# A change to a kernel

A Trainium2 kernel in Tile for eight cores. Each change is traced through the code before it is run; then its result is given, and at the end why.

## The inputs

From the reference program:

~~~python
kernel_name = 'mk_prb_d2_jaxref_r8_f9c1cd'
~~~

The reference program's inputs, by name, type and shape, before any split over the cores:

~~~text
L0_attn_x: bfloat16 [32, 256, 128]
L0_attn_Wq: bfloat16 [128, 128]
L0_attn_bq: bfloat16 [128]
L0_attn_Wdown: bfloat16 [128, 32]
L0_attn_bdown: bfloat16 [32]
L0_attn_Wup: bfloat16 [32, 256]
L0_attn_bup: bfloat16 [256]
L0_attn_Wout: bfloat16 [128, 128]
L0_attn_bout: bfloat16 [128]
L0_ffn_W_gate: bfloat16 [128, 8]
L0_ffn_W_in: bfloat16 [8, 128, 512]
L0_ffn_b_in: bfloat16 [8, 512]
L0_ffn_W_out: bfloat16 [8, 512, 128]
L0_ffn_b_out: bfloat16 [8, 128]
L1_attn_W_in: bfloat16 [128, 384]
L1_attn_b_in: bfloat16 [384]
L1_attn_k0: bfloat16 [1, 128, 128]
L1_attn_k1: bfloat16 [1, 128, 128]
L1_attn_gamma: bfloat16 [128]
L1_attn_beta: bfloat16 [128]
L1_attn_W_out: bfloat16 [128, 128]
L1_attn_b_out: bfloat16 [128]
L1_ffn_gate_w: bfloat16 [8, 128]
L1_ffn_w1: bfloat16 [8, 128, 512]
L1_ffn_b1: bfloat16 [8, 512]
L1_ffn_w2: bfloat16 [8, 512, 128]
L1_ffn_b2: bfloat16 [8, 128]
~~~

## The kernel

This version passes the check below.

~~~python
import numpy as np
import ml_dtypes
import concourse.bass as bass
import concourse.tile as tile
from concourse import mybir
F32 = mybir.dt.float32
BF = mybir.dt.bfloat16
ACT = mybir.ActivationFunctionType
ALU = mybir.AluOpType
AX = mybir.AxisListType
P = 128
NT = 8
NE = 8
EPS = 1e-5
def input_shard_spec():
    return {"L0_attn_x": (("core_a", "core_b", "hbm"), None, None)}
def _dft_tables():
    n = 512
    t = np.arange(256)[:, None].astype(np.float64)
    f = np.arange(256)[None, :].astype(np.float64)
    ang = 2 * np.pi * t * f / n
    fa = np.cos(ang)
    fb = -np.sin(ang)
    fb[:, 0] = (-1.0) ** np.arange(256)
    fwd = np.concatenate([fa, fb], axis=1)
    ia = 2.0 / n * np.cos(ang)
    ia[:, 0] = 1.0 / n
    ib = -2.0 / n * np.sin(ang)
    ib[:, 0] = ((-1.0) ** np.arange(256)) / n
    inv = np.concatenate([ia, ib], axis=1).T
    return fwd.astype(ml_dtypes.bfloat16), np.ascontiguousarray(inv).astype(ml_dtypes.bfloat16)
def kernel(tc: tile.TileContext, ins: dict, outs: list) -> None:
    nc = tc.nc
    fwd_np, inv_np = _dft_tables()
    fwd_d = nc.inline_tensor(fwd_np, name="dftfwd")
    inv_d = nc.inline_tensor(inv_np, name="dftinv")
    ident_d = nc.inline_tensor(np.eye(P, dtype=np.float32), name="identf")
    hs_np = np.zeros((P, 16), np.float32)
    hs_np[np.arange(P), np.arange(P) // 8] = 1.0
    hsum_d = nc.inline_tensor(hs_np.astype(ml_dtypes.bfloat16), name="hsum")
    identb_d = nc.inline_tensor(np.eye(P).astype(ml_dtypes.bfloat16), name="identb")
    kd2 = nc.dram_tensor("kd2", [2, 256, 512], BF)
    vd2 = nc.dram_tensor("vd2", [2, 256, 512], BF)
    atd = nc.dram_tensor("atd", [2, 256, 512], BF)
    from contextlib import ExitStack
    with ExitStack() as ctx:
        const = ctx.enter_context(tc.tile_pool(name="const", bufs=1))
        work = ctx.enter_context(tc.tile_pool(name="work", bufs=2))
        big = ctx.enter_context(tc.tile_pool(name="big", bufs=1))
        hpool = ctx.enter_context(tc.tile_pool(name="hp", bufs=3))
        pup = ctx.enter_context(tc.tile_pool(name="pup", bufs=3, space=bass.MemoryType.PSUM))
        pdn = ctx.enter_context(tc.tile_pool(name="pdn", bufs=2, space=bass.MemoryType.PSUM))
        pms = ctx.enter_context(tc.tile_pool(name="pms", bufs=3, space=bass.MemoryType.PSUM))
        x_sb = const.tile([P, NT, P], BF, name="x_sb")
        xr = ins["L0_attn_x"][:, :, :].rearrange("b (k p) d -> p (b k) d", p=P)
        nc.sync.dma_start(out=x_sb[:, 0:4], in_=xr[:, 0:4])
        nc.scalar.dma_start(out=x_sb[:, 4:8], in_=xr[:, 4:8])
        identf = const.tile([P, P], F32, name="identf_s")
        nc.sync.dma_start(out=identf[:], in_=ident_d[:, :])
        identb = const.tile([P, P], BF, name="identb_s")
        nc.scalar.dma_start(out=identb[:], in_=identb_d[:, :])
        NR = 78
        rows = const.tile([NR, P], BF, name="rows")
        nc.vector.memset(rows[:], 0.0)
        nc.sync.dma_start(out=rows[0:32], in_=ins["L0_ffn_b_in"][:, :].rearrange("e (c p) -> (e c) p", p=P))
        nc.sync.dma_start(out=rows[32:64], in_=ins["L1_ffn_b1"][:, :].rearrange("e (c p) -> (e c) p", p=P))
        nc.sync.dma_start(out=rows[64:72], in_=ins["L1_ffn_gate_w"][:, :])
        nc.scalar.dma_start(out=rows[72:73], in_=ins["L0_attn_bq"][None, :])
        bupv = ins["L0_attn_bup"][:].rearrange("(h two d) -> two h d", two=2, d=8)
        nc.scalar.dma_start(out=rows[73:74].rearrange("o (h d) -> o h d", d=8), in_=bupv[0:1])
        nc.scalar.dma_start(out=rows[74:75].rearrange("o (h d) -> o h d", d=8), in_=bupv[1:2])
        nc.scalar.dma_start(out=rows[75:76], in_=ins["L1_attn_gamma"][None, :])
        nc.scalar.dma_start(out=rows[76:77], in_=ins["L1_attn_beta"][None, :])
        nc.scalar.dma_start(out=rows[77:78, 0:32], in_=ins["L0_attn_bdown"][None, :])
        wq = const.tile([P, P], BF, name="wq")
        nc.sync.dma_start(out=wq[:], in_=ins["L0_attn_Wq"][:, :])
        wdn = const.tile([P, 32], BF, name="wdn")
        nc.sync.dma_start(out=wdn[:], in_=ins["L0_attn_Wdown"][:, :])
        wup = const.tile([32, 256], BF, name="wup")
        nc.sync.dma_start(out=wup[:], in_=ins["L0_attn_Wup"][:, :])
        wg0 = const.tile([P, NE], BF, name="wg0")
        nc.sync.dma_start(out=wg0[:], in_=ins["L0_ffn_W_gate"][:, :])
        wout = const.tile([P, P], BF, name="wout")
        nc.sync.dma_start(out=wout[:], in_=ins["L0_attn_Wout"][:, :])
        hsum = const.tile([P, 16], BF, name="hsum_s")
        nc.sync.dma_start(out=hsum[:], in_=hsum_d[:, :])
        win0 = const.tile([P, NE, 512], BF, name="win0")
        wou0 = const.tile([P, NE, 4, P], BF, name="wou0")
        for q in range(4):
            sl = slice(2 * q, 2 * q + 2)
            nc.sync.dma_start(out=win0[:, sl], in_=ins["L0_ffn_W_in"][sl].rearrange("e d m -> d e m"))
            nc.scalar.dma_start(out=wou0[:, sl], in_=ins["L0_ffn_W_out"][sl].rearrange("e (c p) d -> p e c d", p=P))
        bo0 = const.tile([9, P], BF, name="bo0")
        nc.sync.dma_start(out=bo0[0:8], in_=ins["L0_ffn_b_out"][:, :])
        nc.sync.dma_start(out=bo0[8:9], in_=ins["L0_attn_bout"][None, :])
        bo1 = const.tile([9, P], BF, name="bo1")
        nc.sync.dma_start(out=bo1[0:8], in_=ins["L1_ffn_b2"][:, :])
        nc.sync.dma_start(out=bo1[8:9], in_=ins["L1_attn_b_out"][None, :])
        fwd = const.tile([P, 2, 512], BF, name="fwd")
        nc.sync.dma_start(out=fwd[:], in_=fwd_d[:, :].rearrange("(k p) f -> p k f", p=P))
        inv = const.tile([P, 4, 256], BF, name="inv")
        nc.sync.dma_start(out=inv[:], in_=inv_d[:, :].rearrange("(k p) t -> p k t", p=P))
        kk = const.tile([P, 2, P], BF, name="kk")
        nc.sync.dma_start(out=kk[:, 0], in_=ins["L1_attn_k0"][0])
        nc.sync.dma_start(out=kk[:, 1], in_=ins["L1_attn_k1"][0])
        wi1 = const.tile([P, 384], BF, name="wi1")
        nc.sync.dma_start(out=wi1[:], in_=ins["L1_attn_W_in"][:, :])
        bi1 = const.tile([1, 384], BF, name="bi1")
        nc.sync.dma_start(out=bi1[:], in_=ins["L1_attn_b_in"][None, :])
        wo1 = const.tile([P, P], BF, name="wo1")
        nc.sync.dma_start(out=wo1[:], in_=ins["L1_attn_W_out"][:, :])
        win1 = const.tile([P, NE, 512], BF, name="win1")
        wou1 = const.tile([P, NE, 4, P], BF, name="wou1")
        for q in range(4):
            sl = slice(2 * q, 2 * q + 2)
            nc.sync.dma_start(out=win1[:, sl], in_=ins["L1_ffn_w1"][sl].rearrange("e d m -> d e m"))
            nc.sync.dma_start(out=wou1[:, sl], in_=ins["L1_ffn_w2"][sl].rearrange("e (c p) d -> p e c d", p=P))
        ones = const.tile([1, P], BF, name="ones")
        nc.vector.memset(ones[:], 1.0)
        negh = const.tile([P, NT], F32, name="negh")
        nc.gpsimd.memset(negh[:], -0.5)
        def psm(shape, dt=F32):
            return pms.tile(shape, dt, tag="ms", name="ms")
        def rstd(var_ap, n, tag):
            r = work.tile([P, n], F32, tag="rstd" + tag, name="rstd")
            ve = work.tile([P, n], F32, tag="ve" + tag, name="ve")
            nc.vector.tensor_scalar(ve[:], var_ap, EPS, None, ALU.add)
            nc.gpsimd.tensor_tensor(r[:], ve[:], negh[:, 0:n], ALU.pow)
            return r
        def layernorm(src, tag):
            st = work.tile([P, 4, 6], F32, tag="st" + tag, name="st")
            mv = work.tile([P, 4, 2], F32, tag="mv" + tag, name="mv")
            for t in range(4):
                nc.vector.bn_stats(st[:, t], src[:, t])
                nc.vector.bn_aggr(mv[:, t], st[:, t])
            r = rstd(mv[:, :, 1], 4, tag)
            xn = big.tile([P, 4, P], F32, tag="xn" + tag, name="xn", bufs=2)
            for t in range(4):
                nc.vector.tensor_scalar(xn[:, t], src[:, t], mv[:, t, 0:1], r[:, t:t + 1], ALU.subtract, ALU.mult)
            return xn, mv, r
        def transpose_hilo(xn, tag):
            pt = psm([P, 4, P])
            for t in range(4):
                nc.tensor.transpose(pt[:, t], xn[:, t], identf[:])
            hi = big.tile([P, 4 * P], BF, tag="hi" + tag, name="hi", bufs=2)
            lo = big.tile([P, 4 * P], BF, tag="lo" + tag, name="lo", bufs=2)
            nc.scalar.copy(hi[:], pt[:].rearrange("p a b -> p (a b)"))
            nc.vector.tensor_tensor(lo[:], pt[:].rearrange("p a b -> p (a b)"), hi[:], ALU.subtract)
            return hi, lo
        def gate(hi, lo, wg, tag):
            pl = psm([P, 4, NE])
            for t in range(4):
                sl = slice(t * P, (t + 1) * P)
                nc.tensor.matmul(pl[:, t], hi[:, sl], wg, start=True, stop=False)
                nc.tensor.matmul(pl[:, t], lo[:, sl], wg, start=False, stop=True)
            lg = work.tile([P, 4, NE], F32, tag="lg" + tag, name="lg")
            nc.vector.tensor_copy(lg[:], pl[:])
            m8 = work.tile([P, 4, 8], F32, tag="m8" + tag, name="m8")
            for t in range(4):
                nc.vector.max(m8[:, t], lg[:, t])
            df = work.tile([P, 4], F32, tag="df" + tag, name="df")
            nc.vector.tensor_tensor(df[:], m8[:, :, 0], m8[:, :, 1], ALU.subtract)
            th = work.tile([P, 4], F32, tag="th" + tag, name="th")
            nc.scalar.activation(th[:], df[:], ACT.Tanh, scale=0.5)
            w2 = work.tile([P, 4], F32, tag="w2" + tag, name="w2")
            nc.vector.tensor_scalar(w2[:], th[:], -0.5, 0.5, ALU.mult, ALU.add)
            eq = work.tile([P, 4, NE], F32, tag="eq" + tag, name="eq")
            ge = work.tile([P, 4, NE], F32, tag="ge" + tag, name="ge")
            b8 = lambda ap: ap.unsqueeze(2).to_broadcast([P, 4, NE])
            nc.vector.tensor_tensor(eq[:], lg[:], b8(m8[:, :, 0]), ALU.is_equal)
            nc.vector.tensor_tensor(ge[:], lg[:], b8(m8[:, :, 1]), ALU.is_ge)
            nc.vector.tensor_tensor(eq[:], eq[:], b8(th[:]), ALU.mult)
            nc.vector.tensor_tensor(ge[:], ge[:], b8(w2[:]), ALU.mult)
            c = work.tile([P, 4, 9], F32, tag="c" + tag, name="c")
            nc.vector.memset(c[:, :, 8:9], 1.0)
            nc.vector.tensor_tensor(c[:, :, 0:8], eq[:], ge[:], ALU.add)
            pc = psm([9, 4, P])
            for t in range(4):
                nc.tensor.transpose(pc[:, t], c[:, t], identf[:])
            cT = work.tile([9, 4 * P], BF, tag="cT" + tag, name="cT")
            nc.scalar.copy(cT[:], pc[:].rearrange("p a b -> p (a b)"))
            return c, cT
        def moe(hi, c, win, wou, bcol, acc, init):
            for e in range(NE):
                h = hpool.tile([P, 4, 512], BF, tag="h", name="h")
                for ch in range(4):
                    pu = pup.tile([P, 512], F32, tag="up", name="pu")
                    nc.tensor.matmul(pu[:], win[:, e, ch * P:(ch + 1) * P], hi[:], start=True, stop=True)
                    col = bcol + e * 4 + ch
                    nc.scalar.activation(h[:, ch], pu[:], ACT.Gelu, bias=cols[:, col:col + 1])
                py = pdn.tile([P, 4, P], F32, tag="dn", name="py")
                for t in range(4):
                    for ch in range(4):
                        nc.tensor.matmul(py[:, t], h[:, ch, t * P:(t + 1) * P], wou[:, e, ch], start=(ch == 0), stop=(ch == 3))
                for t in range(4):
                    nc.vector.scalar_tensor_tensor(acc[:, t], py[:, t], c[:, t, e:e + 1], (init if e == 0 else acc)[:, t], ALU.mult, ALU.add)
        pr = psm([P, NR], BF)
        nc.tensor.transpose(pr[:], rows[:], identb[0:NR, 0:NR])
        cols = const.tile([P, NR], F32, name="cols")
        nc.vector.tensor_copy(cols[:], pr[:])
        wg1 = const.tile([P, NE], BF, name="wg1")
        nc.vector.tensor_copy(wg1[:], pr[:, 64:72])
        beta_b = const.tile([P, 1], BF, name="beta_b")
        nc.vector.tensor_copy(beta_b[:], pr[:, 76:77])
        wupk = const.tile([32, 2, P], BF, name="wupk")
        wupr = wup[:].rearrange("l (h two d) -> l two h d", two=2, d=8)
        for i in range(2):
            nc.vector.tensor_copy(wupk[:, i].rearrange("l (h d) -> l h d", d=8), wupr[:, i])
        L0 = []
        for hf in range(2):
            xh = x_sb[:, 4 * hf:4 * hf + 4]
            xn, mv, r = layernorm(xh, "a")
            hi, lo = transpose_hilo(xn, "a")
            c, cT = gate(hi, lo, wg0[:], "a")
            pq = psm([P, 512])
            nc.tensor.matmul(pq[:], wq[:], hi[:], start=True, stop=True)
            qT = work.tile([P, 512], BF, tag="qT", name="qT")
            nc.scalar.activation(qT[:], pq[:], ACT.Identity, bias=cols[:, 72:73])
            pl = psm([32, 512])
            nc.tensor.matmul(pl[:], wdn[:], hi[:], start=True, stop=True)
            latT = work.tile([32, 512], BF, tag="latT", name="latT")
            nc.scalar.activation(latT[:], pl[:], ACT.Identity, bias=cols[0:32, 77:78])
            kvs = []
            for i, dd in ((0, kd2), (1, vd2)):
                pk = psm([P, 512])
                nc.tensor.matmul(pk[:], wupk[:, i], latT[:], start=True, stop=True)
                kT = work.tile([P, 512], BF, tag="kT%d" % i, name="kT")
                nc.scalar.activation(kT[:], pk[:], ACT.Identity, bias=cols[:, 73 + i:74 + i])
                nc.sync.dma_start(out=dd[hf, 0:128], in_=kT[:])
                nc.sync.dma_start(out=dd[hf, 128:256], in_=kT[:])
                ks = big.tile([P, 16, 512], BF, tag="ks%d" % i, name="ks")
                for s4 in range(4):
                    base = dd[hf, 32 * s4:32 * s4 + 128]
                    src = bass.AP(base.tensor, base.offset, [[512, P], [8 * 512, 4], [1, 512]])
                    nc.sync.dma_start(out=ks[:, 4 * s4:4 * s4 + 4], in_=src)
                kvs.append(ks)
            ks, vs = kvs
            for s4 in range(4):
                sl = slice(4 * s4, 4 * s4 + 4)
                nc.vector.tensor_tensor(ks[:, sl], ks[:, sl], qT[:].unsqueeze(1).to_broadcast([P, 4, 512]), ALU.mult)
            att = big.tile([P, 4, 16, 16], BF, tag="att", name="att")
            attT = big.tile([P, 2, 512], BF, tag="attT", name="attT")
            for t2 in range(2):
                ps = psm([P, 2, 16, 16])
                for tt in range(2):
                    t = 2 * t2 + tt
                    for s in range(16):
                        nc.tensor.matmul(ps[:, tt, s], ks[:, s, t * P:(t + 1) * P], hsum[:], start=True, stop=True)
                mx = work.tile([P, 2, 16], F32, tag="mx", name="mx")
                nc.vector.tensor_reduce(mx[:], ps[:].rearrange("p t s h -> p t h s"), AX.X, ALU.max)
                sc = work.tile([P, 2, 16, 16], F32, tag="sc", name="sc")
                for tt in range(2):
                    nc.vector.tensor_tensor(sc[:, tt], ps[:, tt], mx[:, tt].unsqueeze(1).to_broadcast([P, 16, 16]), ALU.subtract)
                ex = work.tile([P, 2, 16, 16], BF, tag="ex", name="ex")
                nc.scalar.activation(ex[:], sc[:], ACT.Exp, scale=float(1.0 / np.sqrt(8.0)))
                sm = work.tile([P, 2, 16], F32, tag="sm", name="sm")
                nc.vector.tensor_reduce(sm[:], ex[:].rearrange("p t s h -> p t h s"), AX.X, ALU.add)
                rc = work.tile([P, 2, 16], F32, tag="rc", name="rc")
                nc.vector.reciprocal(rc[:], sm[:])
                rb = work.tile([P, 2, 16], BF, tag="rb", name="rb")
                nc.vector.tensor_copy(rb[:], rc[:])
                for tt in range(2):
                    nc.vector.tensor_tensor(att[:, 2 * t2 + tt], ex[:, tt], rb[:, tt].unsqueeze(1).to_broadcast([P, 16, 16]), ALU.mult)
            for g in range(2):
                pt = psm([P, 4, P], BF)
                for t in range(4):
                    nc.tensor.transpose(pt[:, t], att[:, t, 8 * g:8 * g + 8].rearrange("p s h -> p (s h)"), identb[:])
                nc.scalar.copy(attT[:, g], pt[:].rearrange("p a b -> p (a b)"))
                nc.sync.dma_start(out=atd[hf, 128 * g:128 * g + 128], in_=attT[:, g])
            for s in range(16):
                ab = work.tile([P, 512], BF, tag="ab", name="ab", bufs=4)
                base = atd[hf, 16 * s:16 * s + 16]
                src = bass.AP(base.tensor, base.offset, [[512, 16], [0, 8], [1, 512]])
                nc.sync.dma_start(out=ab[:], in_=src)
                nc.vector.tensor_tensor(vs[:, s], vs[:, s], ab[:], ALU.mult)
            pa = psm([P, 4, P])
            for t in range(4):
                sl = slice(t * P, (t + 1) * P)
                nc.tensor.matmul(pa[:, t], cT[:, sl], bo0[:], start=True, stop=False)
                for s in range(16):
                    nc.tensor.matmul(pa[:, t], vs[:, s, sl], wout[:], start=False, stop=(s == 15))
            acc = big.tile([P, 4, P], F32, tag="acc0", name="acc0", bufs=2)
            accA = big.tile([P, 4, P], F32, tag="accA", name="accA", bufs=2)
            nc.vector.tensor_tensor(accA[:], pa[:], xh, ALU.add)
            moe(hi, c, win0, wou0, 0, acc, accA)
            L0.append(acc)
        wig = const.tile([P, 384], BF, name="wig")
        nc.vector.tensor_scalar(wig[:], wi1[:], cols[:, 75:76], None, ALU.mult)
        pb = psm([1, 384])
        nc.tensor.matmul(pb[:], beta_b[:], wi1[:], start=True, stop=True)
        brow = const.tile([1, 384], BF, name="brow")
        nc.vector.tensor_tensor(brow[:], pb[:], bi1[:], ALU.add)
        pbb = psm([P, 384])
        nc.tensor.matmul(pbb[:], ones[:], brow[:], start=True, stop=True)
        bb = const.tile([P, 384], F32, name="bb")
        nc.scalar.copy(bb[:], pbb[:])
        CT = const.tile([P, 2, 4, 2, P], BF, name="CT")
        for i in range(2):
            pk = psm([P, P], BF)
            nc.tensor.transpose(pk[:], kk[:, i], identb[:])
            kT_ = work.tile([P, P], BF, tag="kTt", name="kTt")
            nc.scalar.copy(kT_[:], pk[:])
            pf = psm([P, 4, P])
            for m in range(4):
                nc.tensor.matmul(pf[:, m], fwd[:, 0, m * P:(m + 1) * P], kT_[:], start=True, stop=True)
            nc.scalar.copy(CT[:, i, 0], pf[:, 0:2])
            nc.scalar.copy(CT[:, i, 3], pf[:, 0:2])
            nc.scalar.copy(CT[:, i, 2], pf[:, 2:4])
            nc.vector.tensor_scalar(CT[:, i, 1], pf[:, 2:4], -1.0, None, ALU.mult)
            nc.vector.tensor_copy(CT[0:1, i, 3, 0], pf[0:1, 2])
            nc.vector.memset(CT[0:1, i, 1, 0], 0.0)
            nc.vector.memset(CT[0:1, i, 2, 0], 0.0)
        def conv(src, i):
            ab = work.tile([P, 4, 256], BF, tag="cab", name="cab")
            for m2 in range(2):
                pf = psm([P, 2, 256])
                for mm in range(2):
                    m = 2 * m2 + mm
                    for k in range(2):
                        nc.tensor.matmul(pf[:, mm], fwd[:, k, m * P:(m + 1) * P], src[:, k], start=(k == 0), stop=(k == 1))
                nc.scalar.copy(ab[:, 2 * m2:2 * m2 + 2], pf[:])
            y = work.tile([P, 4, 256], BF, tag="cy", name="cy")
            t1 = work.tile([P, 2, 256], BF, tag="ct1", name="ct1")
            v4 = lambda ap: ap.rearrange("p k (b d) -> p k b d", b=2)
            cb = lambda j: CT[:, i, j].unsqueeze(2).to_broadcast([P, 2, 2, P])
            for o, (ja, jb) in enumerate(((0, 1), (2, 3))):
                yo = y[:, 2 * o:2 * o + 2]
                nc.vector.tensor_tensor(v4(yo), v4(ab[:, 0:2]), cb(ja), ALU.mult)
                nc.vector.tensor_tensor(v4(t1[:]), v4(ab[:, 2:4]), cb(jb), ALU.mult)
                nc.vector.tensor_tensor(yo, yo, t1[:], ALU.add)
            po = psm([P, 2, 256])
            for k in range(2):
                for m in range(4):
                    nc.tensor.matmul(po[:, k], inv[:, m, k * P:(k + 1) * P], y[:, m], start=(m == 0), stop=(m == 3))
            return po
        every = const.tile([P, 8, 2 * 512], BF, name="every")
        mine = const.tile([P, 2 * 512], BF, name="mine")
        for hf in range(2):
            x1 = L0[hf]
            xn, mv, r1 = layernorm(x1, "b")
            hi, lo = transpose_hilo(xn, "b")
            c, cT = gate(hi, lo, wg1[:], "b")
            v2 = work.tile([P, 4], F32, tag="v2", name="v2")
            nc.vector.tensor_tensor(v2[:], r1[:], r1[:], ALU.mult)
            nc.vector.tensor_tensor(v2[:], v2[:], mv[:, :, 1], ALU.mult)
            r2 = rstd(v2[:], 4, "b2")
            pj = big.tile([P, 3, 2, 2, P], BF, tag="pj", name="pj")
            for t in range(4):
                pp = psm([P, 384])
                nc.tensor.matmul(pp[:], hi[:, t * P:(t + 1) * P], wig[:], start=True, stop=True)
                nc.vector.scalar_tensor_tensor(pj[:, :, t % 2, t // 2], pp[:].rearrange("p (w d) -> p w d", w=3), r2[:, t:t + 1], bb[:].rearrange("p (w d) -> p w d", w=3), ALU.mult, ALU.add)
            f2 = lambda w: pj[:, w].rearrange("p k b d -> p k (b d)")
            y1 = conv(f2(0), 0)
            z1 = work.tile([P, 2, 256], BF, tag="z1", name="z1")
            nc.vector.tensor_tensor(z1[:], y1[:], f2(1), ALU.mult)
            y2 = conv(z1[:], 1)
            z2 = work.tile([P, 2, 256], BF, tag="z2", name="z2")
            nc.vector.tensor_tensor(z2[:], y2[:], f2(2), ALU.mult)
            pz = psm([P, 4, P], BF)
            for t in range(4):
                nc.tensor.transpose(pz[:, t], z2[:, t % 2, (t // 2) * P:(t // 2 + 1) * P], identb[:])
            zT = work.tile([P, 512], BF, tag="zT", name="zT")
            nc.scalar.copy(zT[:], pz[:].rearrange("p a b -> p (a b)"))
            pa = psm([P, 4, P])
            for t in range(4):
                sl = slice(t * P, (t + 1) * P)
                nc.tensor.matmul(pa[:, t], cT[:, sl], bo1[:], start=True, stop=False)
                nc.tensor.matmul(pa[:, t], zT[:, sl], wo1[:], start=False, stop=True)
            acc = big.tile([P, 4, P], F32, tag="acc1", name="acc1", bufs=2)
            xs = big.tile([P, 4, P], F32, tag="xs", name="xs")
            nc.gpsimd.tensor_tensor(xs[:], x1[:], xn[:], ALU.add)
            accB = big.tile([P, 4, P], F32, tag="accB", name="accB")
            nc.vector.tensor_tensor(accB[:], pa[:], xs[:], ALU.add)
            moe(hi, c, win1, wou1, 32, acc, accB)
            nc.vector.tensor_copy(mine[:, hf * 512:(hf + 1) * 512], acc[:].rearrange("p a b -> p (a b)"))
        with tc.collective(replica_groups=[list(range(8))], shared_outs=[every[:]], sems=1) as cc:
            (recv,) = cc.sems
            cc.remote_dma_broadcast_einops(every[:], mine[:], remote_sem=recv, repeat="R p f -> S p R f")
            cc.wait_inc(recv, 16, acquire=[every[:]])
        ov = outs[0][:, :, :].rearrange("(r b) (k p) d -> p r (b k) d", r=8, p=P)
        for r in range(8):
            eng = nc.sync if r % 2 == 0 else nc.scalar
            eng.dma_start(out=ov[:, r], in_=every[:, r].rearrange("p (t d) -> p t d", d=P))
~~~

## The check

Each version is built for the chip and then run in the instruction-level simulator with its race detector on. The run must end, and the outputs must be finite and agree with the reference within bounds. A version can fail by a data race, a semaphore race, a deadlock, NaN or inf, wrong values, a read of memory that it has not written, or a refusal by the build. The simulator fills memory that was never written with NaN and refuses most reads of bytes that still belong to an earlier tile. Tile gives a tile its slot at its first write; tiles of one tag take their slots in the order in which the code first writes them, while other ready work may be reordered; a deadlock over slots is found when the kernel is built.

## Change 1, to the kernel above

~~~diff
--- before.py
+++ after.py
@@ -1,5 +1,6 @@
+from contextlib import ExitStack
+import ml_dtypes
 import numpy as np
-import ml_dtypes
 import concourse.bass as bass
 import concourse.tile as tile
 from concourse import mybir
@@ -19,30 +20,30 @@
     t = np.arange(256)[:, None].astype(np.float64)
     f = np.arange(256)[None, :].astype(np.float64)
     ang = 2 * np.pi * t * f / n
+    alt = (-1.0) ** np.arange(256)
     fa = np.cos(ang)
     fb = -np.sin(ang)
-    fb[:, 0] = (-1.0) ** np.arange(256)
+    fb[:, 0] = alt
     fwd = np.concatenate([fa, fb], axis=1)
     ia = 2.0 / n * np.cos(ang)
     ia[:, 0] = 1.0 / n
     ib = -2.0 / n * np.sin(ang)
-    ib[:, 0] = ((-1.0) ** np.arange(256)) / n
+    ib[:, 0] = alt / n
     inv = np.concatenate([ia, ib], axis=1).T
-    return fwd.astype(ml_dtypes.bfloat16), np.ascontiguousarray(inv).astype(ml_dtypes.bfloat16)
+    fwd2 = fwd.reshape(128, 2, 512)
+    fwdk = fwd[:128].reshape(128, 1, 512)
+    inv2 = inv.reshape(4, 128, 128, 2).transpose(1, 0, 3, 2)
+    return (
+        np.concatenate([fwd2.reshape(128, -1), fwdk.reshape(128, -1), inv2.reshape(128, -1)], axis=1)
+        .astype(ml_dtypes.bfloat16)
+    )
 def kernel(tc: tile.TileContext, ins: dict, outs: list) -> None:
     nc = tc.nc
-    fwd_np, inv_np = _dft_tables()
-    fwd_d = nc.inline_tensor(fwd_np, name="dftfwd")
-    inv_d = nc.inline_tensor(inv_np, name="dftinv")
-    ident_d = nc.inline_tensor(np.eye(P, dtype=np.float32), name="identf")
+    dft_d = nc.inline_tensor(_dft_tables(), name="dfttab")
     hs_np = np.zeros((P, 16), np.float32)
     hs_np[np.arange(P), np.arange(P) // 8] = 1.0
-    hsum_d = nc.inline_tensor(hs_np.astype(ml_dtypes.bfloat16), name="hsum")
-    identb_d = nc.inline_tensor(np.eye(P).astype(ml_dtypes.bfloat16), name="identb")
-    kd2 = nc.dram_tensor("kd2", [2, 256, 512], BF)
-    vd2 = nc.dram_tensor("vd2", [2, 256, 512], BF)
-    atd = nc.dram_tensor("atd", [2, 256, 512], BF)
-    from contextlib import ExitStack
+    cst_d = nc.inline_tensor(np.concatenate([np.eye(P), hs_np], axis=1).astype(ml_dtypes.bfloat16), name="csttab")
+    kd = nc.dram_tensor("kd", [2, P, 512], BF)
     with ExitStack() as ctx:
         const = ctx.enter_context(tc.tile_pool(name="const", bufs=1))
         work = ctx.enter_context(tc.tile_pool(name="work", bufs=2))
@@ -52,69 +53,78 @@
         pdn = ctx.enter_context(tc.tile_pool(name="pdn", bufs=2, space=bass.MemoryType.PSUM))
         pms = ctx.enter_context(tc.tile_pool(name="pms", bufs=3, space=bass.MemoryType.PSUM))
         x_sb = const.tile([P, NT, P], BF, name="x_sb")
-        xr = ins["L0_attn_x"][:, :, :].rearrange("b (k p) d -> p (b k) d", p=P)
-        nc.sync.dma_start(out=x_sb[:, 0:4], in_=xr[:, 0:4])
-        nc.scalar.dma_start(out=x_sb[:, 4:8], in_=xr[:, 4:8])
-        identf = const.tile([P, P], F32, name="identf_s")
-        nc.sync.dma_start(out=identf[:], in_=ident_d[:, :])
-        identb = const.tile([P, P], BF, name="identb_s")
-        nc.scalar.dma_start(out=identb[:], in_=identb_d[:, :])
-        NR = 78
+        xr = ins["L0_attn_x"][:, :, :].rearrange("b (p k) d -> p b (k d)", k=2)
+        xsv = x_sb[:].rearrange("p (b k) d -> p b (k d)", k=2)
+        nc.sync.dma_start(out=xsv[:, 0:2], in_=xr[:, 0:2])
+        cst = const.tile([P, P + 16], BF, name="cst")
+        nc.scalar.dma_start(out=cst[:], in_=cst_d[:, :])
+        identb = cst[:, 0:P]
+        hsum = cst[:, P:P + 16]
+        wg0 = const.tile([P, NE], BF, name="wg0")
+        wq = const.tile([P, P], BF, name="wq")
+        wdn = const.tile([P, 32], BF, name="wdn")
+        wup = const.tile([32, 256], BF, name="wup")
+        wout = const.tile([P, P], BF, name="wout")
+        win0 = const.tile([P, NE, 512], BF, name="win0")
+        wou0 = const.tile([P, NE, 4, P], BF, name="wou0")
+        win1 = const.tile([P, NE, 512], BF, name="win1")
+        wou1 = const.tile([P, NE, 4, P], BF, name="wou1")
+        def load_experts(eng, lo, hi, win, wou, wi_d, wo_d):
+            eng.dma_start(out=win[:, lo:hi], in_=wi_d[lo:hi].rearrange("e d m -> d e m"))
+            eng.dma_start(
+                out=wou[:, lo:hi].rearrange("p e c d -> p e (c d)"),
+                in_=wo_d[lo:hi].rearrange("e (p c) d -> p e (c d)", c=4),
+            )
+        brw = const.tile([16, 512], BF, name="brw")
+        NR = 13
         rows = const.tile([NR, P], BF, name="rows")
         nc.vector.memset(rows[:], 0.0)
-        nc.sync.dma_start(out=rows[0:32], in_=ins["L0_ffn_b_in"][:, :].rearrange("e (c p) -> (e c) p", p=P))
-        nc.sync.dma_start(out=rows[32:64], in_=ins["L1_ffn_b1"][:, :].rearrange("e (c p) -> (e c) p", p=P))
-        nc.sync.dma_start(out=rows[64:72], in_=ins["L1_ffn_gate_w"][:, :])
-        nc.scalar.dma_start(out=rows[72:73], in_=ins["L0_attn_bq"][None, :])
+        nc.scalar.dma_start(out=brw[0:8], in_=ins["L0_ffn_b_in"][:, :])
+        load_experts(nc.scalar, 0, 1, win0, wou0, ins["L0_ffn_W_in"], ins["L0_ffn_W_out"])
+        nc.sync.dma_start(out=wdn[:], in_=ins["L0_attn_Wdown"][:, :])
+        nc.sync.dma_start(out=wup[:], in_=ins["L0_attn_Wup"][:, :])
         bupv = ins["L0_attn_bup"][:].rearrange("(h two d) -> two h d", two=2, d=8)
-        nc.scalar.dma_start(out=rows[73:74].rearrange("o (h d) -> o h d", d=8), in_=bupv[0:1])
-        nc.scalar.dma_start(out=rows[74:75].rearrange("o (h d) -> o h d", d=8), in_=bupv[1:2])
-        nc.scalar.dma_start(out=rows[75:76], in_=ins["L1_attn_gamma"][None, :])
-        nc.scalar.dma_start(out=rows[76:77], in_=ins["L1_attn_beta"][None, :])
-        nc.scalar.dma_start(out=rows[77:78, 0:32], in_=ins["L0_attn_bdown"][None, :])
-        wq = const.tile([P, P], BF, name="wq")
+        nc.sync.dma_start(out=rows[9:10].rearrange("o (h d) -> o h d", d=8), in_=bupv[0:1])
+        nc.sync.dma_start(out=rows[12:13, 0:32], in_=ins["L0_attn_bdown"][None, :])
+        nc.sync.dma_start(out=rows[8:9], in_=ins["L0_attn_bq"][None, :])
         nc.sync.dma_start(out=wq[:], in_=ins["L0_attn_Wq"][:, :])
-        wdn = const.tile([P, 32], BF, name="wdn")
-        nc.sync.dma_start(out=wdn[:], in_=ins["L0_attn_Wdown"][:, :])
-        wup = const.tile([32, 256], BF, name="wup")
-        nc.sync.dma_start(out=wup[:], in_=ins["L0_attn_Wup"][:, :])
-        wg0 = const.tile([P, NE], BF, name="wg0")
         nc.sync.dma_start(out=wg0[:], in_=ins["L0_ffn_W_gate"][:, :])
-        wout = const.tile([P, P], BF, name="wout")
+        nc.sync.dma_start(out=xsv[:, 2:4], in_=xr[:, 2:4])
+        nc.scalar.dma_start(out=brw[8:16], in_=ins["L1_ffn_b1"][:, :])
+        nc.scalar.dma_start(out=rows[0:8], in_=ins["L1_ffn_gate_w"][:, :])
+        nc.scalar.dma_start(out=rows[10:11], in_=ins["L1_attn_gamma"][None, :])
+        nc.scalar.dma_start(out=rows[11:12], in_=ins["L1_attn_beta"][None, :])
+        bvr = const.tile([1, 256], BF, name="bvr")
+        nc.sync.dma_start(out=bvr[:], in_=ins["L0_attn_bup"][None, :])
+        load_experts(nc.sync, 1, 2, win0, wou0, ins["L0_ffn_W_in"], ins["L0_ffn_W_out"])
+        for e in (2, 4, 6):
+            load_experts(nc.sync, e, e + 2, win0, wou0, ins["L0_ffn_W_in"], ins["L0_ffn_W_out"])
         nc.sync.dma_start(out=wout[:], in_=ins["L0_attn_Wout"][:, :])
-        hsum = const.tile([P, 16], BF, name="hsum_s")
-        nc.sync.dma_start(out=hsum[:], in_=hsum_d[:, :])
-        win0 = const.tile([P, NE, 512], BF, name="win0")
-        wou0 = const.tile([P, NE, 4, P], BF, name="wou0")
-        for q in range(4):
-            sl = slice(2 * q, 2 * q + 2)
-            nc.sync.dma_start(out=win0[:, sl], in_=ins["L0_ffn_W_in"][sl].rearrange("e d m -> d e m"))
-            nc.scalar.dma_start(out=wou0[:, sl], in_=ins["L0_ffn_W_out"][sl].rearrange("e (c p) d -> p e c d", p=P))
         bo0 = const.tile([9, P], BF, name="bo0")
         nc.sync.dma_start(out=bo0[0:8], in_=ins["L0_ffn_b_out"][:, :])
         nc.sync.dma_start(out=bo0[8:9], in_=ins["L0_attn_bout"][None, :])
+        def late_loads():
+            nc.sync.dma_start(out=bo1[0:8], in_=ins["L1_ffn_b2"][:, :])
+            nc.sync.dma_start(out=bo1[8:9], in_=ins["L1_attn_b_out"][None, :])
+            nc.sync.dma_start(out=kk[:, 0], in_=ins["L1_attn_k0"][0])
+            nc.sync.dma_start(out=kk[:, 1], in_=ins["L1_attn_k1"][0])
+            nc.sync.dma_start(out=wi1[:], in_=ins["L1_attn_W_in"][:, :])
+            nc.sync.dma_start(out=bi1[:], in_=ins["L1_attn_b_in"][None, :])
+            nc.sync.dma_start(out=wo1[:], in_=ins["L1_attn_W_out"][:, :])
+            nc.sync.dma_start(out=dft[:], in_=dft_d[:, :])
+            for q in range(4):
+                load_experts(nc.sync, 2 * q, 2 * q + 2, win1, wou1, ins["L1_ffn_w1"], ins["L1_ffn_w2"])
         bo1 = const.tile([9, P], BF, name="bo1")
-        nc.sync.dma_start(out=bo1[0:8], in_=ins["L1_ffn_b2"][:, :])
-        nc.sync.dma_start(out=bo1[8:9], in_=ins["L1_attn_b_out"][None, :])
-        fwd = const.tile([P, 2, 512], BF, name="fwd")
-        nc.sync.dma_start(out=fwd[:], in_=fwd_d[:, :].rearrange("(k p) f -> p k f", p=P))
-        inv = const.tile([P, 4, 256], BF, name="inv")
-        nc.sync.dma_start(out=inv[:], in_=inv_d[:, :].rearrange("(k p) t -> p k t", p=P))
         kk = const.tile([P, 2, P], BF, name="kk")
-        nc.sync.dma_start(out=kk[:, 0], in_=ins["L1_attn_k0"][0])
-        nc.sync.dma_start(out=kk[:, 1], in_=ins["L1_attn_k1"][0])
         wi1 = const.tile([P, 384], BF, name="wi1")
-        nc.sync.dma_start(out=wi1[:], in_=ins["L1_attn_W_in"][:, :])
         bi1 = const.tile([1, 384], BF, name="bi1")
-        nc.sync.dma_start(out=bi1[:], in_=ins["L1_attn_b_in"][None, :])
         wo1 = const.tile([P, P], BF, name="wo1")
-        nc.sync.dma_start(out=wo1[:], in_=ins["L1_attn_W_out"][:, :])
-        win1 = const.tile([P, NE, 512], BF, name="win1")
-        wou1 = const.tile([P, NE, 4, P], BF, name="wou1")
-        for q in range(4):
-            sl = slice(2 * q, 2 * q + 2)
-            nc.sync.dma_start(out=win1[:, sl], in_=ins["L1_ffn_w1"][sl].rearrange("e d m -> d e m"))
-            nc.sync.dma_start(out=wou1[:, sl], in_=ins["L1_ffn_w2"][sl].rearrange("e (c p) d -> p e c d", p=P))
+        dft = const.tile([P, 2560], BF, name="dft")
+        fwd = dft[:, 0:1024].rearrange("p (k f) -> p k f", k=2)
+        fwdk = dft[:, 1024:1536]
+        inv = dft[:, 1536:2560].rearrange("p (m k t) -> p m k t", m=4, k=2)
+        identf = const.tile([P, P], F32, name="identf_s")
+        nc.vector.tensor_copy(identf[:], identb)
         ones = const.tile([1, P], BF, name="ones")
         nc.vector.memset(ones[:], 1.0)
         negh = const.tile([P, NT], F32, name="negh")
@@ -180,112 +190,143 @@
             cT = work.tile([9, 4 * P], BF, tag="cT" + tag, name="cT")
             nc.scalar.copy(cT[:], pc[:].rearrange("p a b -> p (a b)"))
             return c, cT
-        def moe(hi, c, win, wou, bcol, acc, init):
+        def moe(hi, c, win, wou, layer, base, last=None):
+            acc = base
             for e in range(NE):
                 h = hpool.tile([P, 4, 512], BF, tag="h", name="h")
+                wv = win[:, e].rearrange("d (m c) -> d c m", c=4)
                 for ch in range(4):
                     pu = pup.tile([P, 512], F32, tag="up", name="pu")
-                    nc.tensor.matmul(pu[:], win[:, e, ch * P:(ch + 1) * P], hi[:], start=True, stop=True)
-                    col = bcol + e * 4 + ch
-                    nc.scalar.activation(h[:, ch], pu[:], ACT.Gelu, bias=cols[:, col:col + 1])
+                    nc.tensor.matmul(pu[:], wv[:, ch], hi[:], start=True, stop=True)
+                    nc.scalar.activation(h[:, ch], pu[:], ACT.Gelu, bias=bcol[:, ch, 8 * layer + e:8 * layer + e + 1])
                 py = pdn.tile([P, 4, P], F32, tag="dn", name="py")
                 for t in range(4):
                     for ch in range(4):
                         nc.tensor.matmul(py[:, t], h[:, ch, t * P:(t + 1) * P], wou[:, e, ch], start=(ch == 0), stop=(ch == 3))
-                for t in range(4):
-                    nc.vector.scalar_tensor_tensor(acc[:, t], py[:, t], c[:, t, e:e + 1], (init if e == 0 else acc)[:, t], ALU.mult, ALU.add)
+                if last is not None and e == NE - 1:
+                    for t in range(4):
+                        nc.vector.scalar_tensor_tensor(last[:, t], py[:, t], c[:, t, e:e + 1], acc[:, t], ALU.mult, ALU.add)
+                    return None
+                z = work.tile([P, 4, P], BF, tag="z", name="z", bufs=3)
+                nc.vector.tensor_tensor(z[:], py[:], c[:, :, e:e + 1].to_broadcast([P, 4, P]), ALU.mult)
+                nacc = big.tile([P, 4, P], F32, tag="acc", name="acc", bufs=4)
+                nc.gpsimd.tensor_tensor(nacc[:], acc[:], z[:], ALU.add)
+                acc = nacc
+            return acc
+        pbc = psm([P, 4, 16], BF)
+        bcol = const.tile([P, 4, 16], F32, name="bcol")
+        bv4 = brw[:].rearrange("e (m c) -> e c m", c=4)
+        for ch in range(4):
+            nc.tensor.transpose(pbc[:, ch], bv4[:, ch], identb[0:16, 0:16])
+        nc.vector.tensor_copy(bcol[:], pbc[:])
         pr = psm([P, NR], BF)
-        nc.tensor.transpose(pr[:], rows[:], identb[0:NR, 0:NR])
+        nc.tensor.transpose(pr[:, 0:NR], rows[:], identb[0:NR, 0:NR])
         cols = const.tile([P, NR], F32, name="cols")
         nc.vector.tensor_copy(cols[:], pr[:])
         wg1 = const.tile([P, NE], BF, name="wg1")
-        nc.vector.tensor_copy(wg1[:], pr[:, 64:72])
+        nc.vector.tensor_copy(wg1[:], pr[:, 0:8])
         beta_b = const.tile([P, 1], BF, name="beta_b")
-        nc.vector.tensor_copy(beta_b[:], pr[:, 76:77])
-        wupk = const.tile([32, 2, P], BF, name="wupk")
-        wupr = wup[:].rearrange("l (h two d) -> l two h d", two=2, d=8)
-        for i in range(2):
-            nc.vector.tensor_copy(wupk[:, i].rearrange("l (h d) -> l h d", d=8), wupr[:, i])
+        nc.vector.tensor_copy(beta_b[:], pr[:, 11:12])
+        wupk = const.tile([32, P], BF, name="wupk")
+        wupv = const.tile([32, P], BF, name="wupv")
+        bvp = const.tile([1, P], BF, name="bvp")
+        nc.vector.tensor_copy(wupk[:].rearrange("l (h d) -> l h d", d=8), wup[:].rearrange("l (h two d) -> l two h d", two=2, d=8)[:, 0])
+        nc.vector.tensor_copy(wupv[:].rearrange("l (d h) -> l d h", d=8), wup[:].rearrange("l (h two d) -> l two d h", two=2, d=8)[:, 1])
+        nc.vector.tensor_copy(bvp[:].rearrange("l (d h) -> l d h", d=8), bvr[:].rearrange("l (h two d) -> l two d h", two=2, d=8)[:, 1])
         L0 = []
         for hf in range(2):
             xh = x_sb[:, 4 * hf:4 * hf + 4]
             xn, mv, r = layernorm(xh, "a")
             hi, lo = transpose_hilo(xn, "a")
             c, cT = gate(hi, lo, wg0[:], "a")
+            pl = psm([32, 512])
+            nc.tensor.matmul(pl[:], wdn[:], hi[:], start=True, stop=True)
+            latT = work.tile([32, 512], BF, tag="latT", name="latT")
+            nc.scalar.activation(latT[:], pl[:], ACT.Identity, bias=cols[0:32, 12:13])
+            pk = psm([P, 512])
+            nc.tensor.matmul(pk[:], wupk[:], latT[:], start=True, stop=True)
+            kT = work.tile([P, 512], BF, tag="kT", name="kT")
+            nc.scalar.activation(kT[:], pk[:], ACT.Identity, bias=cols[:, 9:10])
+            nc.sync.dma_start(out=kd[hf], in_=kT[:])
+            ks = []
+            for g in range(0, 16, 4):
+                kg = big.tile([P, 4, 512], BF, tag="ks", name="ks", bufs=6)
+                ks.append(kg)
+                base = kd[hf, 8 * g:8 * g + 8]
+                src = bass.AP(base.tensor, base.offset, [[0, 16], [512, 8], [8 * 512, 4], [1, 512]])
+                nc.sync.dma_start(out=kg[:], in_=src)
             pq = psm([P, 512])
             nc.tensor.matmul(pq[:], wq[:], hi[:], start=True, stop=True)
             qT = work.tile([P, 512], BF, tag="qT", name="qT")
-            nc.scalar.activation(qT[:], pq[:], ACT.Identity, bias=cols[:, 72:73])
-            pl = psm([32, 512])
-            nc.tensor.matmul(pl[:], wdn[:], hi[:], start=True, stop=True)
-            latT = work.tile([32, 512], BF, tag="latT", name="latT")
-            nc.scalar.activation(latT[:], pl[:], ACT.Identity, bias=cols[0:32, 77:78])
-            kvs = []
-            for i, dd in ((0, kd2), (1, vd2)):
-                pk = psm([P, 512])
-                nc.tensor.matmul(pk[:], wupk[:, i], latT[:], start=True, stop=True)
-                kT = work.tile([P, 512], BF, tag="kT%d" % i, name="kT")
-                nc.scalar.activation(kT[:], pk[:], ACT.Identity, bias=cols[:, 73 + i:74 + i])
-                nc.sync.dma_start(out=dd[hf, 0:128], in_=kT[:])
-                nc.sync.dma_start(out=dd[hf, 128:256], in_=kT[:])
-                ks = big.tile([P, 16, 512], BF, tag="ks%d" % i, name="ks")
-                for s4 in range(4):
-                    base = dd[hf, 32 * s4:32 * s4 + 128]
-                    src = bass.AP(base.tensor, base.offset, [[512, P], [8 * 512, 4], [1, 512]])
-                    nc.sync.dma_start(out=ks[:, 4 * s4:4 * s4 + 4], in_=src)
-                kvs.append(ks)
-            ks, vs = kvs
-            for s4 in range(4):
-                sl = slice(4 * s4, 4 * s4 + 4)
-                nc.vector.tensor_tensor(ks[:, sl], ks[:, sl], qT[:].unsqueeze(1).to_broadcast([P, 4, 512]), ALU.mult)
-            att = big.tile([P, 4, 16, 16], BF, tag="att", name="att")
-            attT = big.tile([P, 2, 512], BF, tag="attT", name="attT")
+            nc.scalar.activation(qT[:], pq[:], ACT.Identity, bias=cols[:, 8:9])
+            pv = psm([P, 4, P])
+            for t in range(4):
+                nc.tensor.matmul(pv[:, t], latT[:, t * P:(t + 1) * P], wupv[:], start=True, stop=False)
+                nc.tensor.matmul(pv[:, t], ones[:], bvp[:], start=False, stop=True)
+            vt = work.tile([P, 4, P], BF, tag="vt", name="vt")
+            nc.scalar.copy(vt[:], pv[:])
+            for kg in ks:
+                nc.vector.tensor_tensor(kg[:], kg[:], qT[:].unsqueeze(1).to_broadcast([P, 4, 512]), ALU.mult)
+            sc = work.tile([P, 4, 16, 16], F32, tag="sc", name="sc", bufs=1)
             for t2 in range(2):
                 ps = psm([P, 2, 16, 16])
                 for tt in range(2):
                     t = 2 * t2 + tt
-                    for s in range(16):
-                        nc.tensor.matmul(ps[:, tt, s], ks[:, s, t * P:(t + 1) * P], hsum[:], start=True, stop=True)
+                    for g in range(16):
+                        nc.tensor.matmul(ps[:, tt, g], ks[g // 4][:, g % 4, t * P:(t + 1) * P], hsum, start=True, stop=True)
+                psv = ps[:].rearrange("p t g h -> p t h g")
                 mx = work.tile([P, 2, 16], F32, tag="mx", name="mx")
-                nc.vector.tensor_reduce(mx[:], ps[:].rearrange("p t s h -> p t h s"), AX.X, ALU.max)
-                sc = work.tile([P, 2, 16, 16], F32, tag="sc", name="sc")
-                for tt in range(2):
-                    nc.vector.tensor_tensor(sc[:, tt], ps[:, tt], mx[:, tt].unsqueeze(1).to_broadcast([P, 16, 16]), ALU.subtract)
-                ex = work.tile([P, 2, 16, 16], BF, tag="ex", name="ex")
-                nc.scalar.activation(ex[:], sc[:], ACT.Exp, scale=float(1.0 / np.sqrt(8.0)))
-                sm = work.tile([P, 2, 16], F32, tag="sm", name="sm")
-                nc.vector.tensor_reduce(sm[:], ex[:].rearrange("p t s h -> p t h s"), AX.X, ALU.add)
-                rc = work.tile([P, 2, 16], F32, tag="rc", name="rc")
-                nc.vector.reciprocal(rc[:], sm[:])
-                rb = work.tile([P, 2, 16], BF, tag="rb", name="rb")
-                nc.vector.tensor_copy(rb[:], rc[:])
-                for tt in range(2):
-                    nc.vector.tensor_tensor(att[:, 2 * t2 + tt], ex[:, tt], rb[:, tt].unsqueeze(1).to_broadcast([P, 16, 16]), ALU.mult)
-            for g in range(2):
-                pt = psm([P, 4, P], BF)
-                for t in range(4):
-                    nc.tensor.transpose(pt[:, t], att[:, t, 8 * g:8 * g + 8].rearrange("p s h -> p (s h)"), identb[:])
-                nc.scalar.copy(attT[:, g], pt[:].rearrange("p a b -> p (a b)"))
-                nc.sync.dma_start(out=atd[hf, 128 * g:128 * g + 128], in_=attT[:, g])
-            for s in range(16):
-                ab = work.tile([P, 512], BF, tag="ab", name="ab", bufs=4)
-                base = atd[hf, 16 * s:16 * s + 16]
-                src = bass.AP(base.tensor, base.offset, [[512, 16], [0, 8], [1, 512]])
-                nc.sync.dma_start(out=ab[:], in_=src)
-                nc.vector.tensor_tensor(vs[:, s], vs[:, s], ab[:], ALU.mult)
+                nc.vector.tensor_reduce(mx[:], psv, AX.X, ALU.max)
+                nc.vector.tensor_tensor(sc[:, 2 * t2:2 * t2 + 2], psv, mx[:].unsqueeze(3).to_broadcast([P, 2, 16, 16]), ALU.subtract)
+            ex = work.tile([P, 4, 16, 16], BF, tag="ex", name="ex")
+            nc.scalar.activation(ex[:], sc[:], ACT.Exp, scale=float(1.0 / np.sqrt(8.0)))
+            sm = work.tile([P, 4, 16], F32, tag="sm", name="sm")
+            nc.vector.tensor_reduce(sm[:], ex[:], AX.X, ALU.add)
+            rc = work.tile([P, 4, 16], F32, tag="rc", name="rc")
+            nc.vector.reciprocal(rc[:], sm[:])
+            t8 = work.tile([P, 4, P, 8], BF, tag="t8", name="t8", bufs=1)
+            for t in range(4):
+                pd = big.tile([P, 16, 8, 16], BF, tag="pd", name="pd", bufs=2)
+                nc.vector.tensor_tensor(
+                    pd[:],
+                    ex[:, t].unsqueeze(2).to_broadcast([P, 16, 8, 16]),
+                    vt[:, t].rearrange("p (d g) -> p d g", g=16).unsqueeze(1).to_broadcast([P, 16, 8, 16]),
+                    ALU.mult,
+                )
+                pf = pd[:].rearrange("p h d g -> p (h d) g")
+                nc.vector.tensor_tensor(t8[:, t], pf[:, :, 0:8], pf[:, :, 8:16], ALU.add)
+            t8 = t8[:].rearrange("p t c g -> p (t c) g")
+            t4 = work.tile([P, 512, 4], BF, tag="t4", name="t4", bufs=1)
+            nc.vector.tensor_tensor(t4[:], t8[:, :, 0:4], t8[:, :, 4:8], ALU.add)
+            t2_ = work.tile([P, 512, 2], BF, tag="t2", name="t2", bufs=1)
+            nc.vector.tensor_tensor(t2_[:], t4[:, :, 0:2], t4[:, :, 2:4], ALU.add)
+            t1_ = work.tile([P, 512], F32, tag="t1", name="t1", bufs=1)
+            nc.vector.tensor_tensor(t1_[:], t2_[:, :, 0], t2_[:, :, 1], ALU.add)
+            ob = work.tile([P, 4, P], BF, tag="ob", name="ob")
+            nc.vector.tensor_tensor(
+                ob[:].rearrange("p t (h d) -> p (t h) d", d=8),
+                t1_[:].rearrange("p (a d) -> p a d", d=8),
+                rc[:].rearrange("p t h -> p (t h)").unsqueeze(2).to_broadcast([P, 64, 8]),
+                ALU.mult,
+            )
+            po = psm([P, 4, P], BF)
+            for t in range(4):
+                nc.tensor.transpose(po[:, t], ob[:, t], identb)
+            oT = work.tile([P, 512], BF, tag="oT", name="oT")
+            nc.scalar.copy(oT[:], po[:].rearrange("p a b -> p (a b)"))
             pa = psm([P, 4, P])
             for t in range(4):
                 sl = slice(t * P, (t + 1) * P)
                 nc.tensor.matmul(pa[:, t], cT[:, sl], bo0[:], start=True, stop=False)
-                for s in range(16):
-                    nc.tensor.matmul(pa[:, t], vs[:, s, sl], wout[:], start=False, stop=(s == 15))
-            acc = big.tile([P, 4, P], F32, tag="acc0", name="acc0", bufs=2)
-            accA = big.tile([P, 4, P], F32, tag="accA", name="accA", bufs=2)
-            nc.vector.tensor_tensor(accA[:], pa[:], xh, ALU.add)
-            moe(hi, c, win0, wou0, 0, acc, accA)
+                nc.tensor.matmul(pa[:, t], oT[:, sl], wout[:], start=False, stop=True)
+            att_o = big.tile([P, 4, P], F32, tag="att_o", name="att_o", bufs=2)
+            nc.vector.tensor_tensor(att_o[:], pa[:], xh, ALU.add)
+            acc = moe(hi, c, win0, wou0, 0, att_o)
             L0.append(acc)
+            if hf == 0:
+                late_loads()
         wig = const.tile([P, 384], BF, name="wig")
-        nc.vector.tensor_scalar(wig[:], wi1[:], cols[:, 75:76], None, ALU.mult)
+        nc.vector.tensor_scalar(wig[:], wi1[:], cols[:, 10:11], None, ALU.mult)
         pb = psm([1, 384])
         nc.tensor.matmul(pb[:], beta_b[:], wi1[:], start=True, stop=True)
         brow = const.tile([1, 384], BF, name="brow")
@@ -297,12 +338,12 @@
         CT = const.tile([P, 2, 4, 2, P], BF, name="CT")
         for i in range(2):
             pk = psm([P, P], BF)
-            nc.tensor.transpose(pk[:], kk[:, i], identb[:])
+            nc.tensor.transpose(pk[:], kk[:, i], identb)
             kT_ = work.tile([P, P], BF, tag="kTt", name="kTt")
             nc.scalar.copy(kT_[:], pk[:])
             pf = psm([P, 4, P])
             for m in range(4):
-                nc.tensor.matmul(pf[:, m], fwd[:, 0, m * P:(m + 1) * P], kT_[:], start=True, stop=True)
+                nc.tensor.matmul(pf[:, m], fwdk[:, m * P:(m + 1) * P], kT_[:], start=True, stop=True)
             nc.scalar.copy(CT[:, i, 0], pf[:, 0:2])
             nc.scalar.copy(CT[:, i, 3], pf[:, 0:2])
             nc.scalar.copy(CT[:, i, 2], pf[:, 2:4])
@@ -331,10 +372,13 @@
             po = psm([P, 2, 256])
             for k in range(2):
                 for m in range(4):
-                    nc.tensor.matmul(po[:, k], inv[:, m, k * P:(k + 1) * P], y[:, m], start=(m == 0), stop=(m == 3))
+                    nc.tensor.matmul(po[:, k], inv[:, m, k], y[:, m], start=(m == 0), stop=(m == 3))
             return po
-        every = const.tile([P, 8, 2 * 512], BF, name="every")
-        mine = const.tile([P, 2 * 512], BF, name="mine")
+        every = [const.tile([P, 8, 512], BF, name="every%d" % i) for i in range(2)]
+        mine = const.tile([P, 2, 4, P], BF, name="mine")
+        ov = outs[0][:, :, :].rearrange("(r b) (p k) d -> p r b (k d)", r=8, k=2)
+        coll = tc.collective(replica_groups=[list(range(8))], shared_outs=[every[0][:], every[1][:]], sems=2)
+        cc = coll.__enter__()
         for hf in range(2):
             x1 = L0[hf]
             xn, mv, r1 = layernorm(x1, "b")
@@ -358,7 +402,7 @@
             nc.vector.tensor_tensor(z2[:], y2[:], f2(2), ALU.mult)
             pz = psm([P, 4, P], BF)
             for t in range(4):
-                nc.tensor.transpose(pz[:, t], z2[:, t % 2, (t // 2) * P:(t // 2 + 1) * P], identb[:])
+                nc.tensor.transpose(pz[:, t], z2[:, t % 2, (t // 2) * P:(t // 2 + 1) * P], identb)
             zT = work.tile([P, 512], BF, tag="zT", name="zT")
             nc.scalar.copy(zT[:], pz[:].rearrange("p a b -> p (a b)"))
             pa = psm([P, 4, P])
@@ -366,18 +410,15 @@
                 sl = slice(t * P, (t + 1) * P)
                 nc.tensor.matmul(pa[:, t], cT[:, sl], bo1[:], start=True, stop=False)
                 nc.tensor.matmul(pa[:, t], zT[:, sl], wo1[:], start=False, stop=True)
-            acc = big.tile([P, 4, P], F32, tag="acc1", name="acc1", bufs=2)
             xs = big.tile([P, 4, P], F32, tag="xs", name="xs")
             nc.gpsimd.tensor_tensor(xs[:], x1[:], xn[:], ALU.add)
             accB = big.tile([P, 4, P], F32, tag="accB", name="accB")
             nc.vector.tensor_tensor(accB[:], pa[:], xs[:], ALU.add)
-            moe(hi, c, win1, wou1, 32, acc, accB)
-            nc.vector.tensor_copy(mine[:, hf * 512:(hf + 1) * 512], acc[:].rearrange("p a b -> p (a b)"))
-        with tc.collective(replica_groups=[list(range(8))], shared_outs=[every[:]], sems=1) as cc:
-            (recv,) = cc.sems
-            cc.remote_dma_broadcast_einops(every[:], mine[:], remote_sem=recv, repeat="R p f -> S p R f")
-            cc.wait_inc(recv, 16, acquire=[every[:]])
-        ov = outs[0][:, :, :].rearrange("(r b) (k p) d -> p r (b k) d", r=8, p=P)
-        for r in range(8):
-            eng = nc.sync if r % 2 == 0 else nc.scalar
-            eng.dma_start(out=ov[:, r], in_=every[:, r].rearrange("p (t d) -> p t d", d=P))
+            moe(hi, c, win1, wou1, 1, accB, last=mine[:, hf])
+            cc.remote_dma_broadcast_einops(every[hf][:], mine[:, hf].rearrange("p t d -> p (t d)"), remote_sem=cc.sems[hf], repeat="R p f -> S p R f")
+            cc.wait_inc(cc.sems[hf], 16, acquire=[every[hf][:]])
+            for b in range(2):
+                for r2_ in range(2):
+                    eng = nc.sync if r2_ else nc.scalar
+                    eng.dma_start(out=ov[:, 4 * r2_:4 * r2_ + 4, 2 * hf + b], in_=every[hf][:, 4 * r2_:4 * r2_ + 4].rearrange("p r (b f) -> p r b f", b=2)[:, :, b])
+        coll.__exit__(None, None, None)
~~~

### Trace

1. Hunks in order.
- `_dft_tables` returns one [128, 2560] table. The inline tensors become `dft_d` and `cst_d`. `kd` replaces `kd2`, `vd2` and `atd`.
- Tokens are taken as `(p k)`. `load_experts` loads hidden rows as `(p c)`. `brw` [16, 512] and `rows` [13, P] hold the biases. `late_loads` defers the layer 1 loads.
- `moe` writes fresh `acc` tiles (bufs=4) through `z` (bufs=3).
- The `pbc`/`bcol`, `wupv` and `bvp` setup is new, and `wupk` is now [32, P].
- Attention uses `ks` (bufs=6), `vt`, `sc`, `ex`, `pd`, `t8`, `t4`, `t2`, `t1`, `ob` and `oT`.
- `conv` reads `inv[:, m, k]`. `every` is two tiles, the collective has two semaphores, and the output goes out per half.

2. Does the token permutation agree everywhere? `xr` places token 2p+k at tile t = 2b+k. `fwd.reshape(128, 2, 512)` puts row 2p+k at `[p, k]`. `pj[:, :, t % 2, t // 2]` uses the same k. `inv.reshape(4, 128, 128, 2).transpose(1, 0, 3, 2)` gives `[p, m, k, t]` with token 2t+k. The filter uses `fwdk = fwd[:128]`, the same rows as the old `fwd[:, 0]`. Columns 1024 + 512 + 1024 = 2560 match `dft`. `ov` also uses `(p k)`. This closes.

3. Do the hidden units agree? `wv[:, ch]` takes column 4m+ch, `wou` row 4p+c, and `bv4[:, ch]` entry 4m+ch, read as `bcol[:, ch, 8 * layer + e]`. All agree for ch = 0 and ch = 3. `brw` is loaded whole, rows 0:8 and 8:16.

4. `rows` indices: 0:8 gate, 8 bq, 9 bup, 10 gamma, 11 beta, 12 bdown. The reads use 8, 9, 10, 11, 12 and `pr[:, 0:8]`. The memset covers the remainder. The transpose writes 13 bf16 elements. The Trainium skill's PSUM page says an odd count zeroes the half-word after the last element; that half-word is at byte 26 of a tile padded to a bank, and nobody reads it. The values stand.

5. Attention. The source `[[0, 16], [512, 8], [8 * 512, 4], [1, 512]]` gives partition (h, d), slot j the row 8(g+j)+d. For g = 0 that is rows 0..31, for g = 12 rows 96..127, in bounds of 128. `ps[:, tt, g, h]` is q_h·k_g, and the softmax runs over g. The old code ran over s with head h+s, the same set. `vt` is (d, g) through `wupv` and `bvp`; `pd` is (h, d, g); the folds 16→8→4→2→1 sum g; `ob` is h·8+d as `wout` expects. `sm` is F32. Free dimensions number at most three on the vector operands, as in the old `cb` broadcast. The source has four dimensions against [128, 4, 512]; the printed lines do not show a limit on that.

6. Slots of `acc`. In half 0, eight tiles are written, with two live at a time, and the last is held in `L0[0]`. Half 1 works with three free slots and holds `L0[1]`. In layer 1, two slots remain for a chain needing two; `accB` is separate. With slots from a free pool this ends. For `ks`, half 1 gets two free slots, and the other two wait on half 0's score matmuls, which precede it. No cycle appears.

7. First writes. `late_loads()` runs at `hf == 0`, before `wig`, `CT` and layer 1 read `wi1`, `kk` and `dft`. `identf` is copied from `identb`, loaded earlier. Reads of `kd` follow its write through tracked DRAM, the same form as the old `kd2`.

8. Collective. `cc.sems[hf]` is separate per half, each waited at 16 with `acquire=[every[hf][:]]` before the output DMAs. `mine[:, 1]` is disjoint from the `mine[:, 0]` in flight. What `__enter__` and `__exit__` emit is not printed.

9. PSUM: 3 + 2 + 3 = 8 banks, every new tile at most 2 KiB. In `pv` each group finishes before the next start clears the bits.

10. SBUF: does the new set fit? Bytes per partition, const pool first.
- Expert weights 4 × 8192 = 32768; `every` 16384; `dft` 5120; `CT` 4096; `x_sb` 2048; `mine` 2048; `bb` 1536; `brw` 1024.
- `wi1`, `bi1`, `wig`, `brow` 3072; `wup`, `bvr`, `kk`, `identf` 2048.
- `wq`, `wout`, `rows`, `bo0`, `bo1`, `wo1`, `ones`, `bcol`, `wupk`, `wupv`, `bvp` 11 × 256 = 2816.
- `cst` 288, `wdn` 64, `cols` 64, and `wg0`, `negh`, `wg1`, `beta_b` 128.
- Sum 73504.

11. Pool big:
- `xn` two tags × 2 × 2048 = 8192; `hi`/`lo` four tags × 2 × 1024 = 8192.
- `ks` 6 × 4096 = 24576; `pd` 2 × 4096 = 8192; `acc` 4 × 2048 = 8192; `att_o` 4096; `pj` 3072; `xs` and `accB` 4096.
- Sum 68608. Pool hp: 3 × 4096 = 12288.

12. Pool work, two buffers unless stated:
- norm tiles 896; gate tiles for both tags 7168; `z` 3 × 1024 = 3072.
- `latT`, `kT`, `qT`, `vt` 8192; `sc` one buffer 4096; `mx` 256; `ex` 4096; `sm` and `rc` 1024.
- `t8` 4·128·8·2 = 8192; `t4` 4096; `t2` 2048; `t1` 2048; `ob` and `oT` 4096.
- `kTt` 512; `cab` and `cy` 8192; `ct1` 2048; `v2` 64; `z1`, `z2`, `zT` 6144.
- Sum 66240.

13. Total 73504 + 68608 + 12288 + 66240 = 220640 bytes. The Trainium skill's SBUF page gives 224 KiB active and about 208 KiB usable after the 16 KiB descriptor scratch, that is 212992. The excess is 7648. Could the method overcount? The old kernel by the same method: const 70688, big 72704, hp 12288, work 44352, total 200032, which fits. Growth is const +2816, big −4096, work +21888, and the four fold tiles alone give 16384 of it. All pools stay open in one `ExitStack` to the end, so no pool's space returns for another. With `ks` at four buffers the sum would be 212448, just inside; `bufs=6` adds 8192 and goes past. The suspicion stands, short only of a builder that leaves the scratch out (229376).

14. Weighing: layouts, indices, slots and semaphores close on the printed lines. The SBUF total passes the usable size by 7648 bytes, independent of schedule and met at build, before any run. The lesser doubts are the four-dimensional `kd` source and the odd transpose, also build matters. The forecast is a refusal by the build for lack of space.

Verdict before the run: the build refuses it (chance of passing: 35 in 100).

### Result

The version was refused by the build.

~~~text
ValueError: Not enough space for pool "hp" with 12 kb per partition, max_allocated=0 in MemoryType.SB. There was 4.375 kb per partition left
Pool allocated at kernel.py:63
~~~

## Trying a fix

Step 13 found this: "hp" needs 12 kb (12288 bytes) and 4.375 kb (4480) is left, so 7808 bytes are missing, near its 7648. Padding likely explains the difference. Setting `ks` from `bufs=6` to four frees 8192 and still holds one half's four groups.

~~~diff
--- before.py
+++ after.py
@@ -251,5 +251,5 @@
             ks = []
             for g in range(0, 16, 4):
-                kg = big.tile([P, 4, 512], BF, tag="ks", name="ks", bufs=6)
+                kg = big.tile([P, 4, 512], BF, tag="ks", name="ks", bufs=4)
                 ks.append(kg)
                 base = kd[hf, 8 * g:8 * g + 8]
~~~

The space left for "hp" becomes 4480 + 8192 = 12672 bytes against 12288, a margin of 384. Half 1's `ks` loads now wait for half 0's score matmuls, which need nothing from half 1, so no slot cycle forms. Faults the refusal may have hidden are the four-dimensional `kd` source, the 13-column bf16 transpose and the longer collective; they are the main risk. Chance of passing: 73 in 100.

The patched version was refused by the build.

~~~text
ValueError: Unable to balance aps with more than 3 dims for APs ks_268 and kd with shapes [128, 4, 1, 512] and [16, 8, 4, 512]; aps [[2048, 128], [512, 4], [1, 1], [1, 512]] and [[0, 16], [512, 8], [4096, 4], [1, 512]]
Generated at kernel.py:257
ant_traceback:   File "test.py", line 543, in test_kernel
_ret = kernel(tc, ins, outs)
File "kernel.py", line 257, in kernel
nc.sync.dma_start(out=kg[:], in_=src)
I-269:  SP DMACopy wait:S[DMAHW1_88]>=80 wait:S[DMAHW5_88]>=80 out=[sym_ap(ks_268)] in=[sym_ap(kd)] queue=qSPDynamicHW mode=Copy oob_is_err=True cce_op=AluOpType.bypass single_packet=False ant_dge_precooked=False  update:S[DMAHW1_88]+=16 layer=timed_kernel
~~~

### A second try, on top of the first

The first fault is gone: the pools fit, and a fault it hid now shows, the doubt left open in step 5. The message gives `ks_268` as [128, 4, 1, 512] and `kd` as [16, 8, 4, 512]. In `kd`'s pattern neither steps 0 and 512 nor 512 and 4096 fold into one, so four dimensions remain against a limit of 3. The change's `src` set this off; the old `ab` load had only 16, 8 and 512. The repair must keep row 8(g+j)+d in slot j for all 16 heads. One DMA per slot drops the dimension of 4; splitting by head would need 16 DMAs per group. The other printed DMAs need at most three.

~~~diff
--- before.py
+++ after.py
@@ -253,7 +253,8 @@
                 kg = big.tile([P, 4, 512], BF, tag="ks", name="ks", bufs=4)
                 ks.append(kg)
-                base = kd[hf, 8 * g:8 * g + 8]
-                src = bass.AP(base.tensor, base.offset, [[0, 16], [512, 8], [8 * 512, 4], [1, 512]])
-                nc.sync.dma_start(out=kg[:], in_=src)
+                for j in range(4):
+                    base = kd[hf, 8 * (g + j):8 * (g + j) + 8]
+                    src = bass.AP(base.tensor, base.offset, [[0, 16], [512, 8], [1, 512]])
+                    nc.sync.dma_start(out=kg[:, j], in_=src)
             pq = psm([P, 512])
             nc.tensor.matmul(pq[:], wq[:], hi[:], start=True, stop=True)
~~~

Each DMA now pairs 128 partitions of 512 elements with 16, 8 and 512, three dimensions like the old `ab` load. The last, g + j = 15, reads rows 120 to 127 of 128. The four writes of a `kg` are disjoint, and space is unchanged. What may still show is the 13-column transpose, the collective held open across the loop, or the looser bf16 rounding in attention. Chance of passing: 72 in 100.

The patched version passed the check.

The pass confirms that both faults are cured for the check; the patched version was not run on a chip. The first try's "Padding likely explains the difference" is a guess that the sums do not bear out: steps 10 to 12 already round small tiles to 32 bytes, and no printed line explains the remaining 160. The patch gives up the two spare `ks` slots for half 1's early loads and issues 16 `ks` loads per half instead of four.

## Why change 1 failed

Two limits of the build decide the case. Every pool stays open in one `ExitStack`, so the pool sizes add up against about 208 KiB per partition, as the Trainium skill's SBUF page gives it. Before the change the total was 200032 bytes, and the unchanged `hp` fitted. The change adds 21888 to work, 16384 of it in `t8`, `t4`, `t2` and `t1`, and 2816 to const, and takes only 4096 off big.

The second rule comes from the second message: when the two sides of a DMA are balanced, neither may have more than three dimensions. The earlier `ks` load kept within it because its 128 partitions were one dimension of step 512, beside 4 and 512. Repeating eight rows for 16 heads turns the partitions into two dimensions, which leaves room only for the 512 contiguous elements.

On a chip. The build refuses this version, so no program exists and nothing reaches a chip.

The trace in hindsight. The forecast was right. Step 13 decided it, on the sums of steps 10 to 12, which recount exactly.

Steps 13 and 14 misstate the size: "The excess is 7648" and "by 7648 bytes". The message gives 12288 − 4480 = 7808, which is 160 more. Step 13's remark that `ks` at four buffers would be "just inside" is borne out; by the message the margin is 384 bytes.

The result settles step 13's doubt about "a builder that leaves the scratch out": with 229376 bytes, hp would have fitted. Step 5's doubt about the four-dimensional `kd` source, which step 14 ranks among "the lesser doubts", was a second fault that the first refusal hid. The other one there, the odd transpose of step 4, is in the patched version and passed. Step 8 leaves open what `__enter__` and `__exit__` emit, since it is not printed; the collective held open across the loop also passed the check.

To carry over. When a rewrite adds intermediate tiles to pools that all stay open together, add up every tag times its buffers, rounded up, against about 208 KiB per partition. The message names the pool that no longer fits, here the unchanged `hp`, which need not be the pool that grew. A refusal for space can hide another: for each DMA, count on each side the dimensions that do not fold, at most three.
